# A change to a kernel

A Trainium2 kernel in raw Bass. Each change is traced through the code before it is run; then its result is given, and at the end why.

## The inputs

From the reference program:

~~~python
kernel_name = 'mk_prb_d2_jaxref_r8_f4cc2d'
~~~

The reference program's inputs, by name, type and shape:

~~~text
L0_attn_hidden_states: float32 [1, 1024, 512]
L0_attn_q_a_w: float32 [512, 192]
L0_attn_q_a_norm_w: float32 [192]
L0_attn_q_b_w: float32 [192, 6144]
L0_attn_kv_a_w: float32 [512, 128]
L0_attn_kv_a_norm_w: float32 [64]
L0_attn_kv_b_w: float32 [64, 8192]
L0_attn_o_w: float32 [4096, 512]
L0_attn_idx_wq_w: float32 [512, 2048]
L0_attn_idx_wk_w: float32 [512, 128]
L0_attn_idx_weights_w: float32 [512, 16]
L0_ffn_w1: float32 [1376, 512]
L0_ffn_w3: float32 [1376, 512]
L0_ffn_w2: float32 [512, 1376]
L0_ffn_lora_A1: float32 [16, 512]
L0_ffn_lora_B1: float32 [1376, 16]
L0_ffn_lora_A3: float32 [16, 512]
L0_ffn_lora_B3: float32 [1376, 16]
L0_ffn_lora_A2: float32 [16, 1376]
L0_ffn_lora_B2: float32 [512, 16]
L1_attn_Wq: float32 [512, 512]
L1_attn_Wkv: float32 [512, 256]
L1_attn_Wo: float32 [512, 512]
L1_attn_bo: float32 [512]
L1_ffn_inter_w: float32 [512, 2048]
L1_ffn_inter_b: float32 [2048]
L1_ffn_output_w: float32 [2048, 512]
L1_ffn_output_b: float32 [512]
~~~

## The kernel

This version passes the check below. Parts that the changes do not touch are left out, as marked.

~~~python
from contextlib import ExitStack
import numpy as np
import concourse.bass as bass
from concourse import mybir
F32 = mybir.dt.float32
F32R = mybir.dt.float32r
BF16 = mybir.dt.bfloat16
ALU = mybir.AluOpType
ACT = mybir.ActivationFunctionType
AX_X = mybir.AxisListType.X
P = 128
S = 1024
D = 512
ST = S // P
DT = D // P
HALF = 512
PAIR = 2 * P
EPS = 1e-5
H = 32
NOPE, ROPE, VD = 128, 64, 128
QKD = NOPE + ROPE
QR, KVR = 192, 64
QLOAD = ((0, 0, 0, P), (1, 0, P, QR), (1, QR - P, P, QR))
IH, ID, TOPK = 16, 128, 128
# ... lines 25 to 32 left out
START = 1
TAKEN = -3.0e38
MASK_OFF = [P * t * (t + 1) // 2 for t in range(ST + 1)]
def f32(ap):
    return ap.bitcast(F32)
class Ctx:
# ... lines 39 to 41 left out
    def sb(self, name, shape, dt=F32):
        return self.stack.enter_context(self.nc.sbuf_tensor(name, shape, dt))
    def sem(self, name):
        if name in Ctx.named:
            return Ctx.named[name]
        s = self.sem_stack.enter_context(self.nc.semaphore(name))
        self.mine.append(s)
        return s
    def sems(self, name, n):
        return [self.sem(f"{name}{i}") for i in range(n)]
    def begin(self):
        old = [s for c in Ctx.finished for s in c.mine]
# ... lines 54 to 71 left out
        for c in Ctx.finished:
            c.sem_stack.close()
        Ctx.finished = []
    def finish(self):
        Ctx.finished.append(self)
def names(prefix, plain, **counted):
    return [prefix + n for n in plain.split()] + [f"{prefix}{n}{i}" for n, k in counted.items() for i in range(k)]
INDEX_AND_NETWORK = names("ix_", "iqh_done iql_done wc_done scored fqkv_in fo_in f_turned fT_done folded rot_done abs_done "
                          "vo_done abs_out vo_out rot_passed", relu_done=2, added=2)
INDEX_AND_NETWORK += names("f0_", "zero b2_in b2_turned b2_high b2_low wf_done wh_done wl_done a2_high a2_low folded2 "
                           "w2f_done hidden h_done g_done gh_done gl_done w2h_done w2l_done used summed x_in x_done",
                           w2_in=2)
ATTENTION0 = names("a0_", "scored max_done exp_done inv_done norm_done turned ctx_done weighed ctx_out", pt_done=3)
# ... lines 85 to 91 stand in the diff
LAYER1 += names("ga_", "scored max_done turned nt_done sel_done weighed ctx_done", q_in=3, k_in=3, shift_in=3, st_done=2,
                exp_done=2)
LAYER1 += names("t_", "bias_in bias_done x_ready w2h_done w2l_done h_done gh_done gl_done used summed x_done stored",
                w1_in=2, w2_in=4)
def reserve(nc, wanted):
    c = Ctx(nc, None)
    for n in wanted:
        Ctx.named[n] = c.sem(n)
# ... lines 100 to 107 left out
def pause(eng, sem, value, passed):
    eng.wait_ge(sem, START + value)
# ... lines 110 to 118 left out
def opening(nc, ce, later, ix, ps, ident, ident_d, strip, strip_d, x, x_dram, q_b_w, kv_b_w, o_w, wabs_d, wvo_d, idx, xnh, xnl,
            q_a_w, kv_a_w, wk_w, ww_w, qn_w, kvn_w, rope_t, xq, kh, kl, vst, ikh, ikl, aw, sg):
# ... lines 121 to 126 left out
    with ExitStack() as st:
        cf = Ctx(nc, st)
        wq = cf.sb("op_wq", [P, NS, 2, 2 * QKD])
# ... lines 130 to 156 left out
        (ident_in, strip_in, w_in, c_in, stat, var_done, std_done, rstd_done, xn_done, x_turned, xh_done, xl_done, wh_done,
         wl_done, w_turned, wT_done, folded, abs_done, vo_done, pe_copied, latted, lat_done, dve_step, ss_done, rms_done,
         tok_done, turned, hi_done, lo_done, vh_done) = (ce.sem("op_" + n) for n in names)
        x_in = ce.sems("op_x_in", ST)
        raw_in, abs_out, vo_out = (ce.sems("op_" + n, NS) for n in ("raw_in", "abs_out", "vo_out"))
        wo_in = ce.sems("op_wo_in", NO)
# ... lines 163 to 454 left out
def index_weights(cx, ce, wq_w):
    return dict(w=cx.sb("ix_w", [P, 2, DT, P]), wh=cx.sb("ix_wh", [P, 2, DT, P], F32R),
                wl=cx.sb("ix_wl", [P, 2, DT, P], F32R), raw_in=ce.sems("ix_raw_in", 2), wh_done=ce.sem("ix_wh_done"),
                wl_done=ce.sem("ix_wl_done"), projected=ce.sem("ix_projected"), w_v=wq_w.rearrange("(k p) (j a n) -> j p a k n", p=P, a=2, n=ID))
def index_queries(pe, ps, ix, xnh, xnl, a, piece):
    h, k = divmod(piece, DT)
    at = slice(max(h * HALF, P), (h + 1) * HALF)
# ... lines 462 to 536 left out
def index_scores(nc, ps, xnh, xnl, ix, ikh, ikl, aw, sg, idx, ident, q_b_w, kv_b_w, o_w, wabs_d, wvo_d,
                 fz):
    with ExitStack() as st:
        c = Ctx(nc, st)
        w, wh, wl, w_v = ix["w"], ix["wh"], ix["wl"], ix["w_v"]
        raw_in, wh_done, wl_done = ix["raw_in"], ix["wh_done"], ix["wl_done"]
# ... lines 543 to 548 left out
        iqh_done, iql_done, wc_done, scored = (
# ... lines 550 to 579 left out
        with nc.Block() as block:
# ... lines 581 to 706 left out
            def _(act):
# ... lines 708 to 724 left out
                def relus(i, a, more, last):
                    act.wait_ge(wc_done, START + i * 2 + a + 1)
                    for t in range(FIRST, ST):
# ... lines 728 to 744 left out
                        act.activation(r[:, u % 2, 0:W], slots[u % 2][:, 0:W], ACT.Relu,
                                       scale=awc[:, a, t:t + 1]).then_inc(relu_done[u % 2], 1)
# ... lines 747 to 785 left out
def lora_ffn(nc, tag, ps, ident, xnh, xnl, x, x_dram, fz, w2, A2, B2, beside, qm, qsems, first_weights, table_d, tables, top_done):
# ... lines 787 to 790 left out
    with ExitStack() as st:
# ... lines 792 to 823 left out
        with nc.Block() as block:
            @block.sync
            def _(sp):
# ... lines 827 to 830 left out
                def first(u):
# ... lines 832 to 942 left out
            def _(act):
# ... lines 944 to 1012 left out
                for k in range(1, NC):
                    highs(k)
                    if k == 4:
                        act.wait_ge(qsems["raw_in"], START + 16)
                        act.copy(q_wh, wraw).then_inc(qsems["wh_done"], 1)
# ... lines 1018 to 1020 left out
            def _(pool):
                def low(u):
                    n = size[u // 2]
                    pool.wait_ge(wf_done, START + u + 1)
                    pool.wait_ge(wh_done, START + u + 1)
                    pool.tensor_tensor(split(wl[:, u % 4])[:, :, 0:n], split(wf[:, u % 4])[:, :, 0:n],
                                       split(f32(wh[:, u % 4]))[:, :, 0:n], ALU.subtract).then_inc(wl_done, 1)
# ... lines 1028 to 1053 left out
                pool.wait_ge(wl_done, START + 1)
                low(1)
                pool.wait_ge(wl_done, START + 2)
                low_b(3)
                low_a2(0)
                for u in range(NU):
                    if u + AHEAD < NU:
                        low(u + AHEAD)
                        pool.wait_ge(wl_done, START + u + AHEAD + 1)
# ... lines 1063 to 1075 left out
                for k in range(1, NC):
                    lows(k)
                    if k == 4:
                        pool.wait_ge(qsems["wh_done"], START + 1)
                        pool.tensor_tensor(q_wl, wraw, f32(q_wh), ALU.subtract).then_inc(qsems["wl_done"], 1)
            @block.vector
            def _(dve):
                beside(dve)
                dve.wait_ge(x_in, START + 16 * ST)
                for t in range(ST):
                    dve.wait_ge(summed, START + t + 1)
                    dve.tensor_tensor(x[:, t], ps[:, t, :], x[:, t], ALU.add).then_inc(x_done, 1)
        c.finish()
def latent_attention(nc, tag, ps, maskb, scale, kh, kl, vst, qwork, ctx_d, load_first, renew):
    IT = H // 2
    NU = 2 * ST
    AHEAD = 7
    NT = 3
    CPH = 12
    NBUF = 3
    with ExitStack() as st:
        c = Ctx(nc, st)
        sm = [c.sb(f"{tag}_sm{k}", [P, (S, HALF)[k]]) for k in range(2)]
        p = [c.sb(f"{tag}_p{k}", [P, 2, (S, HALF)[k]]) for k in range(2)]
        nmax = c.sb(tag + "_nmax", [P, 4])
        rsum = c.sb(tag + "_rsum", [P, 4])
        rinv = c.sb(tag + "_rinv", [P, 4])
        pt = [c.sb(f"{tag}_pt{g}", [P, NBUF, 4 * g + 4, HALF]) for g in range(2)]
        ctxst = c.sb(tag + "_ctxst", [P, S])
        (scored, max_done, exp_done, inv_done, norm_done, turned, ctx_done) = (
            c.sem(f"{tag}_{n}") for n in ("scored", "max_done", "exp_done", "inv_done", "norm_done", "turned", "ctx_done"))
        pt_done = c.sems(tag + "_pt_done", NT)
        weighed, ctx_out = c.sem(tag + "_weighed"), c.sem(tag + "_ctx_out")
        slots = [ps[:, 0:2, :].rearrange("p b n -> p (b n)"), ps[:, 2, :]]
        bank_t = (3, 4, 5)
        bank_c = 6
        STEPS = [(0, j) for j in range(4)] + [(1, j) for j in range(8)]
        NSTEP = len(STEPS)
        AT = {14: (0, 1), 15: (2, 3), 16: (4,), 17: (5, 6), 18: (7,), 19: (8,), 20: (9, 10), 21: (11,)}
        sems = dict(scored=scored)
# ... lines 1116 to 1125 left out
        def run(step):
            for u in range(-AHEAD, 0):
                step(0, u, IT)
            for i in range(IT):
                for u in range(NU):
                    step(i, u, IT - 1 - i)
        def there(v, left):
            return v >= 0 and (v < NU or left > 0)
        def place(i, v):
            n = 2 * i + v // ST
            _, t, _, _ = unit(v % NU)
            return n % NBUF, t // 4, slice((t % 4) * P, (t % 4 + 1) * P)
        q = qwork["make"](c, sems)
        c.begin()
        with nc.Block() as block:
            @block.tensor
            def _(pe):
                qh, ql = qwork["bufs"]
                def scores(i, v):
                    a, t, kind, w = unit(v % NU)
                    q["ready"](pe, i, v)
                    if v >= 2 or i > 0:
                        pe.wait_ge(max_done, START + i * NU + v - 1)
                    at = slice(t * P, (t + 1) * P)
                    for j, (l, r) in enumerate(((qh, kh), (qh, kl), (ql, kh))):
# ... lines 1151 to 1154 left out
                    ins.then_inc(scored, 1)
                def turn(i, v):
                    _, t, kind, w = unit(v % NU)
                    pe.wait_ge(norm_done, START + i * NU + v + 1)
                    for n, j0, m in chunks_of(v):
                        if v >= 2 or i > 0:
                            pe.wait_ge(pt_done[n % NT], START + (i * 2 + v // ST) * (CPH // NT) + n // NT)
# ... lines 1162 to 1165 left out
                        ins.then_inc(turned, 1)
                def weigh(i, s):
                    half, j = STEPS[s]
                    off = max(j * P - half * HALF, 0)
                    if j == 0:
                        for n in range(NT):
                            pe.wait_ge(pt_done[n], START + (i * 2 + 2) * (CPH // NT))
                        if i * 2 + half:
                            pe.wait_ge(ctx_done, START + i * 2 + half)
# ... lines 1175 to 1178 left out
                    ins.then_inc(weighed, 1)
# ... lines 1180 to 1192 left out
                for u in range(NU, 22):
                    for s in AT[u]:
                        weigh(IT - 1, s)
            @block.vector
            def _(dve):
                def maximum(i, v):
                    a, t, kind, w = unit(v % NU)
                    dve.wait_ge(scored, START + i * NU + v + 1)
                    dve.tensor_tensor_reduce(out=sm[kind][:, 0:w], in0=slots[kind][:, 0:w],
                                             in1=maskb[:, MASK_OFF[t]:MASK_OFF[t + 1]],
                                             scale=-scale, scalar=3.0e38, op0=ALU.add, op1=ALU.min,
                                             accum_out=nmax[:, v % 4:v % 4 + 1]).then_inc(max_done, 1)
                def inverse(i, v):
                    k = v % 4
                    dve.wait_ge(exp_done, START + i * NU + v + 1)
                    dve.reciprocal(rinv[:, k:k + 1], rsum[:, k:k + 1]).then_inc(inv_done, 1)
                def keep(i, v):
                    buf, g, at = place(i, v)
                    for n, j0, m in chunks_of(v):
                        if n % NT:
                            dve.wait_ge(turned, START + (i * 2 + v // ST) * CPH + n + 1)
                            dve.tensor_copy(pt[g][:, buf, j0:j0 + m, at],
                                            bank4(ps, bank_t[n % NT])[:, 0:m]).then_inc(pt_done[n % NT], 1)
# ... lines 1216 to 1226 left out
            def _(act):
                def exponential(i, v):
                    a, t, kind, w = unit(v % NU)
                    act.wait_ge(max_done, START + i * NU + v + 1)
                    before = i * NU + v - 4
                    if before >= 0:
                        act.wait_ge(turned, START + before // ST * CPH + chunks_of(before % NU)[-1][0] + 1)
                    act.activation(p[kind][:, v // 2 % 2, 0:w], sm[kind][:, 0:w], ACT.Exp,
                                   bias=nmax[:, v % 4:v % 4 + 1], scale=-1.0,
                                   accum_out=rsum[:, v % 4:v % 4 + 1]).then_inc(exp_done, 1)
                def keep(i, v):
                    buf, g, at = place(i, v)
                    for n, j0, m in chunks_of(v):
                        if n % NT == 0:
                            if v % ST == 0 and i * 2 + v // ST >= NBUF:
                                act.wait_ge(weighed, START + ((i * 2 + v // ST - NBUF) // 2 + 1) * NSTEP)
                            act.wait_ge(turned, START + (i * 2 + v // ST) * CPH + n + 1)
                            act.copy(pt[g][:, buf, j0:j0 + m, at], bank4(ps, bank_t[n % NT])[:, 0:m]).then_inc(
                                pt_done[n % NT], 1)
                def take_ctx(i, half):
                    act.wait_ge(weighed, START + i * NSTEP + (4, NSTEP)[half])
                    if i > 0:
                        act.wait_ge(ctx_out, START + i * 16)
                    act.copy(ctxst[:, half * HALF:(half + 1) * HALF], ps[:, bank_c, :]).then_inc(ctx_done, 1)
                def step(i, u, left):
                    if u == 0 and i > 0:
                        take_ctx(i - 1, 0)
                    if u == 6 and i > 0:
                        take_ctx(i - 1, 1)
                    if there(u + 6, left):
# ... lines 1257 to 1262 left out
                take_ctx(IT - 1, 0)
                take_ctx(IT - 1, 1)
            @block.gpsimd
            def _(pool):
                def normalise(i, v):
                    a, t, kind, w = unit(v % NU)
                    pool.wait_ge(inv_done, START + i * NU + v + 1)
                    mine = p[kind][:, v // 2 % 2, 0:w]
                    pool.tensor_scalar(mine, mine, rinv[:, v % 4:v % 4 + 1], 1.0, ALU.mult, ALU.mult).then_inc(
                        norm_done, 1)
# ... lines 1273 to 1279 left out
            def _(sp):
                q["sp_first"](sp)
                for i in range(IT):
                    q["sp"](sp, i, IT - 1 - i)
                    if i == 0:
                        renew(sp)
                    if i == IT - 1:
                        q["tables_free"](sp)
                        sp.wait_ge(ctx_out, START + 16 * OUT_SLOTS)
                        for k in range(OUT_SLOTS):
# ... lines 1290 to 1296 stand in the diff
    pieces = [(2, 0, 0), (4, 0, 1), (7, 1, 0), (10, 1, 1)]
    NPC = len(pieces)
    W_STEP = 12
    FIRST = 0
# ... lines 1301 to 1306 left out
    def make(c, sems):
# ... lines 1308 to 1312 left out
        raw_in, tab_in, wh_done, wl_done = (qsems[n] for n in ("raw_in", "tab_in", "wh_done", "wl_done"))
        q_mm, q_evac, add_done, qh_done, q_lo_done = (
            c.sem("lq_" + n) for n in ("q_mm", "q_evac", "add_done", "qh_done", "q_lo_done"))
        scored = sems["scored"]
# ... lines 1317 to 1320 left out
        def of_step(u, left):
            return [k for k, (s, _, _) in enumerate(pieces) if s == u and left > 0]
        def pe_piece(pe, pair, k):
            _, a, g = pieces[k]
            n = pair * NPC + k
            pe.wait_ge(wl_done, START + pair + 1)
            if pair != FIRST:
                pe.wait_ge(q_evac, START + n)
            at = slice(g * HALF, (g + 1) * HALF)
            parts = ((wh[:, 0, a], xq[:, 0, at]), (wh[:, 0, a], xq[:, 2, at]), (wl[:, 0, a], xq[:, 0, at]),
                     (wh[:, 1, a], xq[:, 1, at]), (wl[:, 1, a], xq[:, 1, at]))
            for h, (left, right) in enumerate(parts):
# ... lines 1333 to 1335 left out
        def dve_piece(dve, pair, k):
# ... lines 1337 to 1341 left out
            at = slice(g * HALF, (g + 1) * HALF)
# ... lines 1343 to 1350 left out
        def act_high(act, pair, k):
            _, a, g = pieces[k]
            act.wait_ge(add_done, START + pair * NPC + k + 1)
            if pair > 0:
                act.wait_ge(scored, START + (pair - 1) * 2 * ST + (a + 1) * ST)
# ... lines 1356 to 1361 left out
        def act_weights(act, pair):
            act.wait_ge(raw_in, START + pair * 16 + 16)
            act.wait_ge(q_mm, START + pair * NPC)
            act.copy(wh, wraw).then_inc(wh_done, 1)
        def pool_weights(pool, pair):
            pool.wait_ge(wh_done, START + pair + 1)
            pool.tensor_tensor(wl, wraw, f32(wh), ALU.subtract).then_inc(wl_done, 1)
# ... lines 1369 to 1422 left out
        def sp_hook(sp, i, left):
            if left > 1:
                sp.wait_ge(wl_done, START + i + 2)
# ... lines 1426 to 1433 left out
NB1 = 3
KR1 = 3 * HD1
KQ1 = 2 * KR1
UNITS1 = REP1 * ST
def loaded(g):
    return 16 * 6 * (g // NB1 + (2 if g % NB1 == 0 else 1))
def shift_group(sp, qst, nT, first, g):
    b = g % NB1
    sp.wait_ge(first["nt_done"], START + g + 1)
    for h in range(REP1):
        r0 = KQ1 + h % 2
        sp.dma_start(f32(qst[r0:r0 + 1, b, h // 2]).rearrange("o (t n) -> o t n", n=P),
                     nT[h * ST:(h + 1) * ST, g % 2]).then_inc(first["shift_in"][b], 16)
def load_group(sp, qkd, qst, kst, q_in, k_in, g, at=slice(0, S)):
    b = g % NB1
    q_v = qkd[:, 0:D, :].rearrange("l (g h a p) t -> g a l p h t", h=2, a=2, p=HD1)
    k_v = qkd[:, D:, :].rearrange("l (g p) t -> g l p t", p=HD1)
    for a in range(2):
        for r, l in enumerate((0, 0, 1)):
            r0 = KR1 * a + r * HD1
            sp.dma_start(f32(kst[r0:r0 + HD1, b, a, at]), k_v[g][l][:, at]).then_inc(k_in[b], 16)
        for r, l in enumerate((0, 1, 0)):
            r0 = KR1 * a + r * HD1
            sp.dma_start(f32(qst[r0:r0 + HD1, b, :, at]), q_v[g][a][l][:, :, at]).then_inc(q_in[b], 16)
OUT_SLOTS = 4
def load_outputs(sp, ctxn, ctx_d, wvo_d, raw_in, half, k):
    cr, wr = (ctxn[:, m:m + 2].rearrange("p m (h n) -> p (m h) n", h=2) for m in (0, 2))
    s = k % OUT_SLOTS
# ... lines 1462 to 1468 stand in the diff
    NT1 = NQ + 1
    KD = G1 * HD1
    NW = D + 2 * KD
    BLOCKS = [NQ] + list(range(NQ)) + [NQ + 1]
# ... lines 1473 to 1488 left out
    lows = [n for n, task in enumerate(tasks) if task[0] == "T"]
    with ExitStack() as st:
        cf = Ctx(nc, st)
        w = ahead["r"]
        wh_more = cf.sb("oq_wh", [P, 2, DT, P], F32R)
        wh = [t[:, k] for t in (ahead["h"], ahead["l"], wh_more) for k in range(2)]
# ... lines 1495 to 1502 left out
        def four(t, m):
            return t[:, m:m + 2].rearrange("p m (h n) -> p (m h) n", h=2)
        ch, cl, oh_w, ol_w = four(oh, 0), four(oh, 2), four(ol, 0), four(ol, 2)
# ... lines 1506 to 1514 stand in the diff
        wq_v = wq.rearrange("(k p) n -> p k n", p=P)
        wkv_v = wkv.rearrange("(k p) (g e n) -> k e p g n", p=P, e=2, n=HD1)
        steps = [(half, k, k % NS, half * NK // NS + k // NS) for half in range(2) for k in range(NK)]
        c.begin()
        with nc.Block() as block:
            @block.sync
            def _(sp):
                def load_block(n):
                    m = BLOCKS[n]
                    if n >= 2:
                        sp.wait_ge(wl_done, START + n - 1)
# ... lines 1526 to 1529 left out
                            sp.dma_start(w[:, n % 2, k].rearrange("p (g n) -> p g n", n=HD1),
                                         wkv_v[k][m - NQ]).then_inc(w_in[n % 2], 16)
                for half, k, s, u in steps:
# ... lines 1533 to 1538 stand in the diff
                for n, i in enumerate(lows):
                    _, m, h = tasks[i]
                    at = slice(h * HALF, (h + 1) * HALF)
                    sp.wait_ge(lo_done, START + n + 1)
                    for l, o in enumerate((oh, ol)):
# ... lines 1544 to 1554 stand in the diff
                    sp.wait_ge(stored[m], START + 64)
            @block.gpsimd
            def _(pool):
                def low_block(n):
                    pool.wait_ge(wh_done, START + n + 1)
                    at = slice(BLOCKS[n] * P, (BLOCKS[n] + 1) * P)
                    pool.tensor_tensor(wl[:, :, at], w[:, n % 2], f32(wh[BLOCKS[n]]), ALU.subtract).then_inc(wl_done, 1)
                for half, k, s, u in steps:
                    pool.wait_ge(split_done[s], START + u + 1)
                    pool.tensor_tensor(ol_w[:, s], wr[:, s], f32(oh_w[:, s]), ALU.subtract).then_inc(wvl_done[s], 1)
                    if (half, k) in SPLIT_AT:
# ... lines 1566 to 1578 stand in the diff
                    act.wait_ge(var_done, START + g + 1)
                    mine = std[:, 4 * g:4 * g + 4]
                    act.activation(mine, mine, ACT.Sqrt).then_inc(std_done, 1)
                def high_x(t):
                    act.wait_ge(turned, START + t + 1)
                    act.copy(xnh[:, :, t * P:(t + 1) * P], bank4(ps, t)).then_inc(xh_done, 1)
                def high_block(n):
                    act.wait_ge(w_in[n % 2], START + LANDED[n])
                    act.copy(wh[BLOCKS[n]], w[:, n % 2]).then_inc(wh_done, 1)
                def high(n):
                    kind, m, h = tasks[n]
                    act.wait_ge(done, START + n + 1)
                    if kind == "T":
                        act.copy(oh[:, m, h * HALF:(h + 1) * HALF], ps[:, n % 4, :]).then_inc(hi_done, 1)
                    else:
                        v = ps[:, n % 4, 0:KD].rearrange("p (g n) -> p g n", n=HD1)
                        act.copy(v32[:, m, :, 0:HD1], v).then_inc(hi_done, 1)
# ... lines 1596 to 1607 left out
                for n in range(len(tasks)):
# ... lines 1609 to 1614 left out
                    if n == LAST + 1:
                        act.wait_ge(first["turned"], START + 1)
                        act.copy(nT[:, 0], ps[0:UNITS1, 7, 0:P]).then_inc(first["nt_done"], 1)
# ... lines 1618 to 1620 left out
            def _(dve):
# ... lines 1622 to 1638 left out
                def normal(t):
                    if t >= 4:
                        dve.wait_ge(turned, START + t - 3)
                    dve.tensor_scalar(norm[t % 4], x[:, t], mv[:, t, 0:1], rstd[:, t:t + 1], ALU.subtract,
                                      ALU.mult).then_inc(xn_done, 1)
                def low_x(t):
                    dve.wait_ge(xh_done, START + t + 1)
                    at = slice(t * P, (t + 1) * P)
                    dve.tensor_tensor(xnl[:, :, at], bank4(ps, t), f32(xnh[:, :, at]), ALU.subtract).then_inc(xl_done, 1)
                def maximum(v):
                    h, t = units[v]
                    wide = (t + 1) * P
                    dve.wait_ge(first["scored"], START + v + 1)
                    if v >= 2:
                        dve.wait_ge(first["max_done"], START + v - 1)
                    dve.tensor_tensor_reduce(out=ctxn[:, v % 2, 0:wide], in0=slots[v % 2][:, 0:wide], in1=strip[:, S - wide:],
                                             scale=-1.0, scalar=3.0e38, op0=ALU.add, op1=ALU.min,
                                             accum_out=nmax[:, 0, h * ST + t:h * ST + t + 1]).then_inc(first["max_done"], 1)
                def low(n):
                    _, m, h = tasks[n]
                    dve.wait_ge(hi_done, START + n + 1)
                    at = slice(h * HALF, (h + 1) * HALF)
                    dve.tensor_tensor(ol[:, m, at], ps[:, n % 4, :], f32(oh[:, m, at]), ALU.subtract).then_inc(lo_done, 1)
# ... lines 1662 to 1672 stand in the diff
                        add(2 * (k - 2))
                        add(2 * (k - 2) + 1)
                    if k == 4:
                        measure(0)
# ... lines 1677 to 1707 left out
            def _(pe):
                def turn(t):
# ... lines 1710 to 1712 left out
                    ins.then_inc(turned, 1)
                def score(v):
                    h, t = units[v]
                    if v in (0, UNITS1 // 2):
                        pe.wait_ge(q_in[0], START + 96 * (v // (UNITS1 // 2) + 1))
                        pe.wait_ge(k_in[0], START + 96 * (v // (UNITS1 // 2) + 1))
                    if v >= 2:
                        pe.wait_ge(first["max_done"], START + v - 1)
                    wide = (t + 1) * P
                    for k0 in range(0, wide, HALF):
                        k1 = min(k0 + HALF, wide)
                        ins = pe.matmul(slots[v % 2][:, k0:k1], qst[0:KQ1, 0, h // 2, t * P:(t + 1) * P],
                                        kst[0:KQ1, 0, h % 2, k0:k1], start=True, stop=True)
                    ins.then_inc(first["scored"], 1)
                def task(n):
                    kind, m, h = tasks[n]
                    if n == 0:
                        pe.wait_ge(wl_done, START + len(BLOCKS))
# ... lines 1731 to 1733 left out
                    if n >= 4:
                        pe.wait_ge(hi_done, START + n - 3)
                        pe.wait_ge(lo_done, START + len([i for i in lows if i <= n - 4]))
                    for k in range(DT):
                        if kind == "T":
# ... lines 1739 to 1741 left out
                            if k == DT - 1:
                                ins.then_inc(done, 1)
# ... lines 1744 to 1779 left out
    for half in range(2):
# ... lines 1781 to 1787 left out
        for half in range(2):
# ... lines 1789 to 1803 left out
def load_first(sp, ahead, w1, k):
# ... lines 1805 to 1814 left out
def grouped_attention(nc, ps, ident, strip, qkd, raw_d, inv_d, v32, ctxn, qst, kst, q_in, k_in, rest, nmax, nT,
# ... lines 1816 to 1819 left out
    LEAD = 3
    SCALE = HD1 ** -0.5
    KQ = KQ1
    STEPS = [(0, j) for j in range(4)] + [(1, j) for j in range(8)]
    NSTEP = len(STEPS)
    UNITS = UNITS1
# ... lines 1826 to 1835 left out
    with ExitStack() as st:
# ... lines 1837 to 1840 left out
        scored, max_done, turned, nt_done = (first[n] for n in ("scored", "max_done", "turned", "nt_done"))
        shift_in = first["shift_in"]
        sel_done, weighed, ctx_done = (c.sem("ga_" + n) for n in ("sel_done", "weighed", "ctx_done"))
        st_done, exp_done = (c.sems("ga_" + n, 2) for n in ("st_done", "exp_done"))
# ... lines 1845 to 1847 left out
        with nc.Block() as block:
# ... lines 1849 to 1885 left out
            def _(pe):
# ... lines 1887 to 1939 left out
                for g in range(G1):
                    done = lead
                    for s in range(NSTEP):
                        later = g + 1 if s < NSTEP - LEAD else g + 2
                        first = done if s < NSTEP - LEAD else done - UNITS
# ... lines 1945 to 1972 left out
            def _(dve):
                def maximum(g, v):
# ... lines 1975 to 1983 left out
                    dve.tensor_tensor_reduce(out=sm[kind][:, 0:w], in0=slots[kind][:, 0:w], in1=strip[:, S - w:],
                                             scale=-1.0, scalar=3.0e38, op0=ALU.add, op1=ALU.min,
# ... lines 1986 to 1993 left out
            def _(act):
                def exponential(g, s, p):
# ... lines 1996 to 2001 left out
                    act.activation(pt[:, n % RING, 2 * p:2 * p + 2, off:HALF], ps[:, 2 * p:2 * p + 2, 0:q1 - q0], ACT.Exp,
                                   scale=SCALE).then_inc(exp_done[p], 1)
# ... lines 2004 to 2044 left out
def heads_and_ffn(nc, ps, xnh, xnl, x, ctxn, raw_d, inv_d, rest, wo, bo, w1, w2, b2_d, out_d, ahead):
# ... lines 2046 to 2048 left out
    with ExitStack() as st:
# ... lines 2050 to 2077 left out
        with nc.Block() as block:
            @block.sync
            def _(sp):
                def first(k):
# ... lines 2082 to 2209 left out
def top_keys(dve, c_sem, idx, maskb, strip):
# ... lines 2211 to 2222 left out
    for tiles in ((7, 6), (5, 4), (3, 2), (1,)):
        M = len(tiles)
# ... lines 2225 to 2227 left out
        with dve.Fori(0, ROUNDS // 4) as r:
            for k in range(4):
                done = n + 2 * M * k
                for a, t in enumerate(tiles):
                    if k or a == 0:
                        pause(dve, c_sem[0], r * 8 * M + (done - M + a + 1 if k else n), c_sem[2])
                    dve.max(top8[:, a * 8:a * 8 + 8], row(t)).then_inc(c_sem[0], 1)
                for a, t in enumerate(tiles):
                    pause(dve, c_sem[0], r * 8 * M + (done + a + 1), c_sem[2])
# ... lines 2237 to 2243 left out
def two_layers(nc, ins, consts, out):
    ident_d, strip_d, rope_d, cos_d, sin_d = consts
    scratch = lambda name, shape, dt=F32: nc.dram_tensor(name, shape, dt, kind="Internal").ap()
    wabs_d = scratch("wabs_d", (H // 2, P, 2 * PAIR))
    wvo_d = scratch("wvo_d", (H // 2, P, D))
    ctx0_d = scratch("ctx0_d", (H // 2, P, S))
# ... lines 2250 to 2253 left out
    with ExitStack() as top:
        c = Ctx(nc, top)
        ps = top.enter_context(nc.psum_tensor("ps", [P, 8, HALF], F32))
        ident = c.sb("ident", [P, P])
        strip = c.sb("strip", [P, S])
        x = c.sb("x", [P, ST, D])
        idx = c.sb("idx", [P, MASK_OFF[ST]])
        Ctx.named = {}
        first_sems, attention_sems = reserve(nc, INDEX_AND_NETWORK), reserve(nc, ATTENTION0)
        layer1_sems = []
        cj = Ctx(nc, top)
        outs_in = cj.sems("oq_raw_in_", 4)
        Ctx.finished = []
        with ExitStack() as layer0:
            c0 = Ctx(nc, layer0)
            maskb = c0.sb("maskb", [P, MASK_OFF[ST]], BF16)
            kh = c0.sb("kh", [P, S], F32R)
            kl = c0.sb("kl", [P, S], F32R)
            vst = c0.sb("vst", [P, ST, KVR])
            xq = c0.sb("xq", [P, 3, S], F32R)
            qm = query_memory(c0)
            tables = (idx[:, 0:S], idx[:, S:2 * S])
            qsems = {n: c0.sem("lq_" + n) for n in ("raw_in", "tab_in", "wh_done", "wl_done")}
            with ExitStack() as early:
                ce = Ctx(nc, early)
# ... lines 2279 to 2281 left out
                found, top_passed, top_done = ce.sem("top_step"), ce.sem("top_passed"), ce.sem("top_done")
# ... lines 2283 to 2285 left out
                with ExitStack() as index:
                    cx = Ctx(nc, index)
# ... lines 2288 to 2292 left out
                    opening(nc, ce, (first_sems, attention_sems), ix, ps, ident, ident_d, strip, strip_d, x, x0_d, I("L0_attn_q_b_w"), I("L0_attn_kv_b_w"),
                            I("L0_attn_o_w"), wabs_d, wvo_d, idx, xnh, xnl, I("L0_attn_q_a_w"), I("L0_attn_kv_a_w"),
                            I("L0_attn_idx_wk_w"), I("L0_attn_idx_weights_w"), I("L0_attn_q_a_norm_w"),
                            I("L0_attn_kv_a_norm_w"), rope_d, xq, kh, kl, vst, ikh, ikl, aw, sg)
                    index_scores(nc, ps, xnh, xnl, ix, ikh, ikl, aw, sg, idx, ident, I("L0_attn_q_b_w"), I("L0_attn_kv_b_w"),
                                 I("L0_attn_o_w"), wabs_d, wvo_d, fz)
                lora_ffn(nc, "f0", ps, ident, xnh, xnl, x, x0_d, fz, I("L0_ffn_w2"), I("L0_ffn_lora_A2"), I("L0_ffn_lora_B2"),
                         lambda dve: top_keys(dve, (found, top8, top_passed, top_done), idx, maskb, strip), qm, qsems, wabs_d[0],
                         (cos_d, sin_d), tables, top_done)
            qwork = latent_queries(nc, ps, ident, xq, wabs_d, qm, qsems, tables)
            def renew(sp):
                retire(sp, ce)
                retire(sp, first_sems)
                for wanted in (TO_QUERIES, LAYER1):
                    layer1_sems.append(reserve(nc, wanted))
                    announce(sp, layer1_sems[-1])
            latent_attention(nc, "a0", ps, maskb, QKD ** -0.5, kh, kl, vst, qwork, ctx0_d,
                             lambda sp, k: load_outputs(sp, idx[:, 0:DT * S].rearrange("p (k n) -> p k n", k=DT), ctx0_d, wvo_d,
                                                        outs_in, 0, k), renew)
        with ExitStack() as layer1:
            c1 = Ctx(nc, layer1)
            xnh = c1.sb("xnh1", [P, DT, S], F32R)
            xnl = c1.sb("xnl1", [P, DT, S], F32R)
            ca = Ctx(nc, layer1)
            ctxn = idx[:, 0:DT * S].rearrange("p (k n) -> p k n", k=DT)
            rest = dict(raw=ca.sb("raw", [P, 2, HALF]), csum=ca.sb("csum", [P, 2, 2, REP1 * HALF // P]),
                        sums=ca.sb("sums", [P, 2, S]))
            for name in ("inv_done", "norm_done", "inv_out"):
                rest[name] = ca.sem(name)
            for name in ("raw_out", "sum_in", "ctx_in", "scale_in"):
                rest[name] = ca.sems(name, 2)
            ahead = dict(r=ca.sb("ah_r", [P, 2, DT, P]), h=ca.sb("ah_h", [P, 2, DT, P], F32R),
                         l=ca.sb("ah_l", [P, 2, DT, P], F32R), high=ca.sem("ah_high"), low=ca.sem("ah_low"),
                         hidden=ca.sem("ah_hidden"),
                         b1=ca.sb("ah_b1", [P, F1 // P]), b1_in=ca.sem("ah_b1_in"))
            ahead["in"] = ca.sems("ah_in", 2)
            with ExitStack() as inner:
                ci = Ctx(nc, inner)
                v32 = ci.sb("v32", [P, ST, G1, 2 * HD1])
                qst = ci.sb("ga_qst", [P, NB1, 2, S], F32R)
                kst = ci.sb("ga_kst", [P, NB1, 2, S], F32R)
                nmax = ci.sb("ga_nmax", [P, 2, UNITS1])
                nT = idx[0:UNITS1, DT * S:DT * S + 2 * P].rearrange("p (k n) -> p k n", k=2)
                q_in, k_in = ca.sems("ga_q_in", NB1), ca.sems("ga_k_in", NB1)
                first = {n: ca.sem("ga_" + n) for n in ("scored", "max_done", "turned", "nt_done")}
# ... lines 2338 to 2344 stand in the diff
            heads_and_ffn(nc, ps, xnh, xnl, x, ctxn, raw_d, inv_d, rest, I("L1_attn_Wo"), I("L1_attn_bo"),
                          I("L1_ffn_inter_w"), I("L1_ffn_output_w"), I("L1_ffn_output_b"),
                          out.rearrange("b s d -> (b s) d"), ahead)
            ca.finish()
        layer1_sems[1].finish()
        c.finish()
        Ctx(nc, top).begin()
# ... lines 2352 to 2356 left out
def constants():
    ident = np.eye(P, dtype=np.float32)
    strip = np.zeros((P, S), np.float32)
    strip[:, S - P:] = np.where(np.arange(P)[:, None] >= np.arange(P)[None, :], 0.0, MASKED)
# ... lines 2361 to 2366 left out
    return {"c_ident": ident, "c_strip": strip, "c_rope": rope, "c_cosT": cosT, "c_sinT": sinT}
# ... lines 2368 to 2384 left out
~~~

## The check

Each version is built for the chip and then run in the instruction-level simulator with its race detector on. The run must end, and the outputs must be finite and agree with the reference within bounds. A version can fail by a data race, a semaphore race, a deadlock, NaN or inf, wrong values, a read of memory that it has not written, or a refusal by the build. The simulator fills memory that was never written with NaN and refuses most reads of bytes that still belong to an earlier tile. The race detector takes semaphore waits and drains, with what follows from them, as order. Queue order serves between TensorE's matmuls and transposes, except in the row-tile case below; on another engine it does not order a compute instruction's write after an earlier compute instruction's read, whatever the distance. It also counts as data races, when nothing orders them, two engines on one PSUM bank and 32-partition quadrant, reads included; two matmuls from different row tiles of one tiling mode into one bank and quadrant; and two Pool instructions in which different Q7 cores both read or both write the same 16 partitions, the cores being counted from each operand's start partition. A wait on an engine's compute instruction covers its earlier compute instructions. Most reads of SBUF or PSUM bytes last written under another tensor's name are refused, padding included.

## Change 1, to the kernel above

~~~diff
--- before.py
+++ after.py
@@ -85,7 +85,7 @@
 ATTENTION0 += names("lq_", "raw_in tab_in wh_done wl_done q_mm q_evac add_done qh_done q_lo_done")
 ATTENTION0 += names("oq_", "", raw_in_=4)
 TO_QUERIES = names("oq_", "x_done stat var_done std_done rstd_done xn_done turned xh_done xl_done wh_done wl_done done "
-                   "hi_done lo_done ones_done zero_a zero_b", split_done_=4, cl_done_=4, wvl_done_=4, used_=4, stored=5,
+                   "hi_done lo_done ones_done formed", split_done_=4, cl_done_=4, wvl_done_=4, used_=4, stored=5,
                    w_in=2)
 LAYER1 = names("", "inv_done norm_done inv_out", raw_out=2, sum_in=2, ctx_in=2, scale_in=2)
 LAYER1 += names("ah_", "high low hidden b1_in", **{"in": 2})
@@ -1290,7 +1290,6 @@
                             load_first(sp, k)
                     sp.wait_ge(ctx_done, START + 2 * i + 2)
                     sp.dma_start(ctx_d[i], ctxst[:, :]).then_inc(ctx_out, 16)
-                sp.wait_ge(ctx_out, START + 16 * IT)
         c.finish()
 def latent_queries(nc, ps, ident, xq, wabs_d, qm, qsems, tables):
     cosT, sinT = tables
@@ -1462,7 +1461,7 @@
     sp.dma_start(cr[:, s], ctx_d[k][:, half * HALF:(half + 1) * HALF]).then_inc(raw_in[s], 16)
     sp.dma_start(wr[:, s], wvo_d[k]).then_inc(raw_in[s], 16)
 def outputs_to_queries(nc, c, ps, ident, x, ctx_d, wvo_d, raw_in, xnh, xnl, wq, wkv, qkd, v32, ctxn, raw, sums, qst, kst, q_in,
-                       k_in, strip, nmax, nT, first, ahead):
+                       k_in, strip, nmax, nT, first, ahead, ctx_out):
     NS = OUT_SLOTS
     NK = H // 2
     NQ = D // P
@@ -1506,9 +1505,9 @@
         cr, wr = four(ctxn, 0), four(ctxn, 2)
         slots = [ps[:, 4 + 2 * k:6 + 2 * k, :].rearrange("p b n -> p (b n)") for k in range(2)]
         names = ("x_done", "stat", "var_done", "std_done", "rstd_done", "xn_done", "turned", "xh_done", "xl_done",
-                 "wh_done", "wl_done", "done", "hi_done", "lo_done", "ones_done", "zero_a", "zero_b")
+                 "wh_done", "wl_done", "done", "hi_done", "lo_done", "ones_done", "formed")
         (x_done, stat, var_done, std_done, rstd_done, xn_done, turned, xh_done, xl_done, wh_done, wl_done, done,
-         hi_done, lo_done, ones_done, zero_a, zero_b) = (c.sem("oq_" + n) for n in names)
+         hi_done, lo_done, ones_done, formed) = (c.sem("oq_" + n) for n in names)
         split_done, cl_done, wvl_done, used = (
             c.sems(f"oq_{n}_", NS) for n in ("split_done", "cl_done", "wvl_done", "used"))
         stored, w_in = c.sems("oq_stored", NT1), c.sems("oq_w_in", 2)
@@ -1533,6 +1532,8 @@
                     if u:
                         sp.wait_ge(cl_done[s], START + u)
                         sp.wait_ge(wvl_done[s], START + u)
+                        if half == 0:
+                            sp.wait_ge(ctx_out, START + 16 * (k + 1))
                         load_outputs(sp, ctxn, ctx_d, wvo_d, raw_in, half, k)
                     if (half, k) in LOAD_AT:
                         load_block(LOAD_AT[half, k])
@@ -1544,11 +1545,11 @@
                         sp.dma_start(qkd[l][m * P:(m + 1) * P, at], f32(o[:, m, at])).then_inc(stored[m], 16)
                     if m == 0:
                         if h == 0:
-                            sp.wait_ge(zero_a, START + 2)
-                            sp.wait_ge(zero_b, START + 3)
+                            sp.wait_ge(formed, START + 4)
                         sp.wait_ge(stored[NQ], START + 32 * (h + 1))
                         sp.wait_ge(stored[0], START + 32 * (h + 1))
                         load_group(sp, qkd, qst, kst, q_in, k_in, 0, at)
+                sp.wait_ge(formed, START + 8)
                 load_group(sp, qkd, qst, kst, q_in, k_in, 1)
                 shift_group(sp, qst, nT, first, 0)
                 for m in range(1, NQ):
@@ -1566,13 +1567,13 @@
                         low_block(SPLIT_AT[half, k])
                     if (half, k) == (0, 5):
                         pool.memset(v32[:, :, :, HD1:], 1.0).then_inc(ones_done, 1)
-                    if (half, k) == (0, 7):
-                        pool.memset(f32(kst[:, :, 1]), 0.0).then_inc(zero_b, 1)
-                        pool.wait_ge(zero_b, START + 1)
-                        pool.memset(f32(kst[KQ1:KQ1 + 2, :, 1]), 1.0).then_inc(zero_b, 1)
-                        pool.wait_ge(zero_b, START + 2)
-                        pool.memset(f32(kst[KQ1:KQ1 + 1, :, 1]), 0.0).then_inc(zero_b, 1)
-                        pool.wait_ge(zero_b, START + 3)
+                for n, at in enumerate((slice(0, 1), slice(1, NB1))):
+                    pool.memset(f32(kst[:, at, :]), 0.0).then_inc(formed, 1)
+                    pool.wait_ge(formed, START + 4 * n + 1)
+                    pool.memset(f32(kst[KQ1:KQ1 + 1, at, 0]), 1.0).then_inc(formed, 1)
+                    pool.memset(f32(kst[KQ1:KQ1 + 2, at, 1]), 1.0).then_inc(formed, 1)
+                    pool.wait_ge(formed, START + 4 * n + 3)
+                    pool.memset(f32(kst[KQ1:KQ1 + 1, at, 1]), 0.0).then_inc(formed, 1)
             @block.scalar
             def _(act):
                 def root(g):
@@ -1662,11 +1663,6 @@
                 for half, k, s, u in steps:
                     dve.wait_ge(split_done[s], START + u + 1)
                     dve.tensor_tensor(cl[:, s], cr[:, s], f32(ch[:, s]), ALU.subtract).then_inc(cl_done[s], 1)
-                    if (half, k) == (0, 6):
-                        dve.memset(f32(kst[:, :, 0]), 0.0).then_inc(zero_a, 1)
-                    if (half, k) == (0, 8):
-                        dve.wait_ge(zero_a, START + 1)
-                        dve.memset(f32(kst[KQ1:KQ1 + 1, :, 0]), 1.0).then_inc(zero_a, 1)
                     if half == 0:
                         continue
                     if k in (2, 3):
@@ -2338,7 +2334,7 @@
                 first["shift_in"] = ca.sems("ga_shift_in", NB1)
                 outputs_to_queries(nc, ca, ps, ident, x, ctx0_d, wvo_d, outs_in, xnh, xnl, I("L1_attn_Wq"), I("L1_attn_Wkv"), qkd,
                                    v32, ctxn, rest["raw"], rest["sums"], qst, kst, q_in, k_in, strip, nmax, nT, first,
-                                   ahead)
+                                   ahead, attention_sems.sem("a0_ctx_out"))
                 grouped_attention(nc, ps, ident, strip, qkd, raw_d, inv_d, v32, ctxn, qst, kst, q_in, k_in, rest, nmax,
                                   nT, first, ahead, xnh, xnl, I("L1_ffn_inter_w"), I("L1_ffn_inter_b"),
                                   (attention_sems, layer1_sems[0]))
~~~

### Trace

1. Hunks in order:
- `TO_QUERIES`: `zero_a zero_b` become `formed`.
- `latent_attention`: the final SP wait `ctx_out >= START + 16 * IT` is removed.
- `outputs_to_queries` signature: gains `ctx_out`.
- Names tuple: `formed` replaces two names, 16 names for 16 targets.
- SP load loop: in half 0, a wait `START + 16 * (k + 1)` before `load_outputs`.
- SP store loop: `formed` 4 before group 0's loads, `formed` 8 before group 1's.
- Pool: eight memsets of `kst`, placed after the step loop, increment `formed`.
- DVE: two memsets of `kst[:, :, 0]` and one wait on `zero_a` are removed.
- Call: passes `attention_sems.sem("a0_ctx_out")`.

2. Semaphore identity. `sem` returns `Ctx.named[name]` when the name is present. `ATTENTION0` holds `ctx_out` under prefix `a0_`, and `reserve` put it there. The printed `renew` retires `ce` and `first_sems` only, and `(attention_sems, layer1_sems[0])` goes to `grouped_attention` afterwards. The lookup therefore returns the same semaphore that the attention DMAs increment. `formed` is reserved as `oq_formed` and fetched as `"oq_" + n`, so both sides match.

3. Can `ctx_out` at 16*(k+1) be met by the wrong DMA? `take_ctx(i, half)` has ACT wait `START + i * 16` before writing `ctxst`, and SP issues DMA i only after `ctx_done >= 2i + 2`. DMA i-1 is therefore complete before DMA i starts. IT is 16, so the final value is 256. Only one DMA is in flight and each threshold names exactly one transfer.

4. DRAM reads of `ctx_d`. Steps are `(half, k, k % 4, half * 4 + k // 4)`. At half 0, k = 0..3 give u = 0, so no load is issued here; those loads were made after `ctx_out >= START + 64`. k = 4 waits for 80, k = 9 for 160, and k = 15 for 256. Half 1 follows on SP after the wait for 256. Each row is complete before it is read.

5. The other thing the removed wait covered is `ctxst` itself. DMA 15 still reads `ctxst` when the attention block ends and its ExitStack frees the bytes. Who first overwrites them? Layer 1 allocates over the same stack region. From the layer base, `ctxst` lies behind 31744 bytes (`maskb` 9216, `kh` and `kl` 8192, `vst` 2048, `xq` 12288), then `query_memory`, `sm` 6144, `p` 12288, 48 of statistics and `pt` 73728. That is 123952 bytes plus `query_memory`, whose size is not printed. The layer-1 buffers reach this depth inside the `oq_` buffers, some of whose declarations are left out. Operands `ch`, `cl`, `oh_w`, `ol_w` live in `oh` and `ol`, and their first four slots depend on loads k = 0..3 only, which never waited for 256. An engine barrier would not show this SP DMA complete either: the Trainium skill's DMA page says that a DMA's landing is known only by its completion semaphore. An overlap with an early-written buffer is likely, but the exact tensor and `begin` are left out, so this stays a probable data race and not a proven one.

6. Counts of `formed`. For n = 0: zeroing gives 1; after the wait for 1, the two ones-memsets give 2 and 3; after the wait for 3, the last gives 4. For n = 1: zeroing gives 5, wait for 5, two more give 6 and 7, wait for 7, last gives 8. SP waits 4 for buffer 0 and 8 for buffers 1 and 2. All increments come from Pool, so no threshold can be met by a different engine, and SP's waits are reachable.

7. Values in `kst`. Side 0: zero everywhere, row KQ1 one. Side 1: rows KQ1 and KQ1+1 one, then row KQ1 zero. This matches the old final contents. `kst[:, at, :]` covers both sides for all NB1 = 3 buffers. Group 0 uses buffer 0 and group 1 uses buffer 1; group 2 is loaded later, behind the SP wait for 8. The contents are complete before use.

8. Does moving the memsets create a cycle? Pool's step loop waits `split_done`, then it runs the memsets unconditionally. SP reaches `formed` in the later store loop, after its own loading loop. No memset waits on a store, so nothing closes a cycle.

9. Neighbours of each new Pool instruction, with the Q7 cores. `kst` has 128 partitions. The zeroing starts at partition 0, so core 6 writes partitions 96-111 and core k writes 16k..16k+15. The small memsets start at KQ1 = 6 * HD1. `q_v` splits D = 512 as (g h a p), and KQ1 + 2 must fit in 128 partitions; head size 16 gives KQ1 = 96. Whatever the exact HD1, the start is nonzero, so counted from the operand's start, core 0 writes those rows.
- n = 0 zeroing to the ones-memsets: closed by `pool.wait_ge(formed, START + 4 * n + 1)`.
- The two ones-memsets: both start at KQ1, so the same core writes the same group.
- Ones-memsets to the last memset: same start, and a wait for 3 as well.
- Last memset of n = 0, `kst[KQ1:KQ1 + 1, at, 1]`, to the zeroing of n = 1, `kst[:, 1:3, :]`: no wait lies between. The latest wait passed is for 3, while the last memset brings 4.

10. Does disjoint storage save that pair? The bytes differ: buffer 0 against buffers 1 and 2. The race rule, however, concerns different Q7 cores both writing the same 16 partitions. Core 0 writes the group that holds row KQ1, and in the next instruction core 6 writes that group. The Trainium skill's GPSIMD page states that consecutive Pool instructions are no barrier between cores and that core k starts N+1 as soon as its own share of N is done. The removed code ended with `pool.wait_ge(zero_b, START + 3)` after its third and last memset. The new loop has no counterpart at 4, and the next wait, for 5, comes after the zeroing has been issued.

11. Removed DVE memsets: on the DVE, the only wait that went with them was `zero_a >= 1`. The DVE no longer touches `kst`, so `cl_done` and the additions keep their own waits.

12. Weighing. Counts, DRAM order and contents hold. The Pool pair at the n = 0 to n = 1 boundary is unordered on every schedule. The unfinished read of `ctxst` against reused memory is a likely second fault of the same kind, possibly met earlier. Both point to a data race report.

Verdict before the run: it fails with a data race (chance of passing: 5 in 100).

### Result

The version read memory that it had not written, or went out of bounds.

~~~text
RuntimeError: Attempt to read data for sbuf tensor a0_ctxst (id: 77) accessed memory that's potentially conflicting with
  - oq_oh (line 43, 
~~~

## Trying a fix

Step 5 found it: the last read of `a0_ctxst` (id 77) is unfinished when `oq_oh` takes its bytes; line 43 is `sb`, and the rest is cut. The wait for 16 * IT must return. Steps 9 and 10 found the Pool pair, which lacks a wait for `formed` 4.

~~~diff
--- before.py
+++ after.py
@@ -1291,4 +1291,5 @@
                     sp.wait_ge(ctx_done, START + 2 * i + 2)
                     sp.dma_start(ctx_d[i], ctxst[:, :]).then_inc(ctx_out, 16)
+                sp.wait_ge(ctx_out, START + 16 * IT)
         c.finish()
 def latent_queries(nc, ps, ident, xq, wabs_d, qm, qsems, tables):
@@ -1575,4 +1576,5 @@
                     pool.wait_ge(formed, START + 4 * n + 3)
                     pool.memset(f32(kst[KQ1:KQ1 + 1, at, 1]), 0.0).then_inc(formed, 1)
+                    pool.wait_ge(formed, START + 4 * n + 4)
             @block.scalar
             def _(act):
~~~

The SP block again ends only after all 16 stores of `ctxst`, so every later owner of its bytes is covered, whatever the cut list holds. The Pool waits for 4 and 8 match increments already issued and cannot hang. The later `ctx_out` waits stay and are already met. The remaining risk is a hidden fault from moving the `kst` memsets past the step loop, beside left-out lines; it weighs little. Chance of passing: 86 in 100.

The patched version passed the check.

The pass confirms that the restored wait for 16 * IT cures the refused read; the patched version was not run on a chip. The Pool wait had no run alone, so its need is unproven by runs. The first wait holds the block's end for the last store, where, with the loads' own `ctx_out` waits kept, only writers of `ctxst`'s bytes need it; this takes back the removal of that wait, and the overlap is given up. The single `formed` scheme on Pool is kept.

## Why change 1 failed

The deciding rule is the check's own: most reads of SBUF or PSUM bytes last written under another tensor's name are refused. Before the change SP's last wait kept the attention block from ending while its last store could still be reading `ctxst`. The new waits for `START + 16 * (k + 1)` guard loads of `ctx_d`, not this overwrite. A chip could be harmed too: the Trainium skill's DMA page makes the completion semaphore the evidence of landing, so stored context can be corrupted, depending on timing (not run).

The trace in hindsight. Step 5 found the removed protection and the unfinished read, and its sum of 123952 bytes recounts correctly. It went wrong in calling the outcome "a probable data race": the check names a refused read where the bytes were last written under another tensor's name. Step 12's "Both point to a data race report" and the verdict therefore name the wrong kind of failure for `ctxst`.

Step 12 rated the Pool pair certain and the `ctxst` read only likely, though it rightly allowed that the latter might be met earlier. In the printed code the memsets stand after Pool's `for half, k, s, u in steps:` loop, while the write to `oq_oh` likely comes with the first steps, which is a reading of left-out lines; the `ctxst` read is then met first.

The Pool finding of steps 9 and 10 stands as a hazard by the check's rule. No run shows it: the failing run stopped at the other fault, and the patched version, which waits for `START + 4 * n + 4` there, was tried only with both hunks.

To carry over. When a final wait on a DMA that reads a staging buffer is removed, check the reuse of the source bytes separately from the readers of its destination. If the buffer is freed and another name takes its bytes, this check can report a refused read rather than a race.
